# Store-completion semaphores for the softmax denominators split by staging buffer, with every wait on them recounted across the SP, Activation and Vector programs

A Trainium2 kernel in raw Bass, reviewed for correctness before it was run.

## The reference

~~~python
import numpy as np
import jax
import jax.numpy as jnp
def _softmax(x, axis=-1):
    return jax.nn.softmax(x, axis=axis)
def _gelu(x):
    return jax.nn.gelu(x, approximate=True)
def _silu(x):
    return jax.nn.silu(x)
def _sigmoid(x):
    return jax.nn.sigmoid(x)
def _layernorm(x, axis=-1, eps=1e-05):
    m = jnp.mean(x, axis=axis, keepdims=True)
    v = jnp.var(x, axis=axis, keepdims=True)
    return (x - m) / jnp.sqrt(v + eps)
def _scatter_add(tgt, idx, src, axis=0):
    return tgt.at[idx].add(src)
def _segment_sum(src, seg, n):
    return jax.ops.segment_sum(src, seg, n)
kernel_name = 'mk_seq_postln_d1_jaxref_r4_6f3937'
def setup_inputs(seed: int=0):
    np.random.seed(seed)
    _w = jnp.asarray
    def _L0_attn_setup():
        import jax, jax.numpy as jnp
        import numpy as np
        D_MODEL = 256
        N_HEADS = 16
        D_HIDDEN = 1024
        BATCH = 2
        N_CTX = 512
        def _split_heads(t, n_heads):
            B, S, D = t.shape
            return t.reshape(B, S, n_heads, D // n_heads).transpose(0, 2, 1, 3)
        key = jax.random.key(seed)
        ks = jax.random.split(key, 4)
        scale = 0.02
        x = jax.random.normal(ks[0], (BATCH, N_CTX, D_MODEL), dtype=jnp.float32)
        Wk = jax.random.normal(ks[1], (D_MODEL, D_MODEL), dtype=jnp.float32) * scale
        bk = jnp.zeros((D_MODEL,), dtype=jnp.float32)
        Wv = jax.random.normal(ks[2], (D_MODEL, D_HIDDEN), dtype=jnp.float32) * scale
        bv = jnp.zeros((D_HIDDEN,), dtype=jnp.float32)
        Wf = jax.random.normal(ks[3], (D_HIDDEN, D_MODEL), dtype=jnp.float32) * scale
        bf = jnp.zeros((D_MODEL,), dtype=jnp.float32)
        return {'x': x, 'Wk': Wk, 'bk': bk, 'Wv': Wv, 'bv': bv, 'Wf': Wf, 'bf': bf}
    _L0_attn_in = _L0_attn_setup()
    def _L0_ffn_setup():
        import jax, jax.numpy as jnp
        import numpy as np
        DIM = 256
        HIDDEN = 768
        SCALE = 1.0 / 127.0
        def _dequant(w_int, dtype):
            return w_int.astype(dtype) * jnp.asarray(SCALE, dtype)
        key = jax.random.key(seed)
        k_x, k_g, k_u, k_d = jax.random.split(key, 4)
        x = jax.random.normal(k_x, (4, 512, DIM), dtype=jnp.float32)
        w_gate = jax.random.randint(k_g, (HIDDEN, DIM), -127, 128, dtype=jnp.int32)
        w_up = jax.random.randint(k_u, (HIDDEN, DIM), -127, 128, dtype=jnp.int32)
        w_down = jax.random.randint(k_d, (DIM, HIDDEN), -127, 128, dtype=jnp.int32)
        return {'x': x, 'w_gate': w_gate, 'w_up': w_up, 'w_down': w_down}
    _L0_ffn_in = _L0_ffn_setup()
    _d = {'L0_attn_x': _L0_attn_in['x'], 'L0_attn_Wk': _L0_attn_in['Wk'], 'L0_attn_bk': _L0_attn_in['bk'], 'L0_attn_Wv': _L0_attn_in['Wv'], 'L0_attn_bv': _L0_attn_in['bv'], 'L0_attn_Wf': _L0_attn_in['Wf'], 'L0_attn_bf': _L0_attn_in['bf'], 'L0_ffn_w_gate': _L0_ffn_in['w_gate'], 'L0_ffn_w_up': _L0_ffn_in['w_up'], 'L0_ffn_w_down': _L0_ffn_in['w_down']}
    _x0 = _d['L0_attn_x']
    _d['L0_attn_x'] = jax.random.normal(jax.random.fold_in(jax.random.key(seed), 1), (8, 1024, 256), dtype=_x0.dtype)
    del _x0
    return _d
def reference(L0_attn_x, L0_attn_Wk, L0_attn_bk, L0_attn_Wv, L0_attn_bv, L0_attn_Wf, L0_attn_bf, L0_ffn_w_gate, L0_ffn_w_up, L0_ffn_w_down):
    def _L0_attn_ref(x, Wk, bk, Wv, bv, Wf, bf):
        import jax, jax.numpy as jnp
        import numpy as np
        D_MODEL = 256
        N_HEADS = 16
        D_HIDDEN = 1024
        BATCH = 2
        N_CTX = 512
        def _split_heads(t, n_heads):
            B, S, D = t.shape
            return t.reshape(B, S, n_heads, D // n_heads).transpose(0, 2, 1, 3)
        B, S, D = x.shape
        H = N_HEADS
        Q = _split_heads(x, H)
        K = _split_heads(x @ Wk + bk, H)
        V = _split_heads(x @ Wv + bv, H)
        causal = jnp.tril(jnp.ones((S, S), dtype=bool))
        mask = jnp.where(causal, 0.0, -jnp.inf).astype(x.dtype)
        scores = jnp.einsum('bhqd,bhkd->bhqk', Q, K) + mask
        attn = jax.nn.softmax(scores, axis=-1)
        o = jnp.einsum('bhqk,bhkd->bhqd', attn, V)
        o = o.transpose(0, 2, 1, 3).reshape(B, S, -1)
        return x + jax.nn.gelu(o, approximate=False) @ Wf + bf
    def _L0_ffn_ref(x, w_gate, w_up, w_down):
        import jax, jax.numpy as jnp
        import numpy as np
        DIM = 256
        HIDDEN = 768
        SCALE = 1.0 / 127.0
        def _dequant(w_int, dtype):
            return w_int.astype(dtype) * jnp.asarray(SCALE, dtype)
        wg = _dequant(w_gate, x.dtype)
        wu = _dequant(w_up, x.dtype)
        wd = _dequant(w_down, x.dtype)
        gate = jnp.einsum('bsd,hd->bsh', x, wg)
        up = jnp.einsum('bsd,hd->bsh', x, wu)
        h = jax.nn.silu(gate) * up
        return jnp.einsum('bsh,dh->bsd', h, wd)
    x = L0_attn_x
    x = _layernorm(x + _L0_attn_ref(x, L0_attn_Wk, L0_attn_bk, L0_attn_Wv, L0_attn_bv, L0_attn_Wf, L0_attn_bf), axis=-1)
    x = _layernorm(x + _L0_ffn_ref(x, L0_ffn_w_gate, L0_ffn_w_up, L0_ffn_w_down), axis=-1)
    return x
_drawn_inputs = setup_inputs
def setup_inputs(seed=0):
    import zlib
    import numpy as np
    out = dict(_drawn_inputs(seed))
    spreads = {'L0_attn_bk': (0.0, 0.8), 'L0_attn_bv': (0.0, 0.372), 'L0_attn_bf': (0.0, 0.1)}
    factors = {'L0_attn_Wk': 5.078, 'L0_attn_Wv': 4.415}
    for name, (base, spread) in spreads.items():
        noise = np.random.default_rng([zlib.crc32(name.encode()), seed]).standard_normal(out[name].shape)
        drawn = base * np.exp(spread * noise) if base else spread * noise
        out[name] = jnp.asarray(drawn.astype(out[name].dtype))
    for name, factor in factors.items():
        out[name] = (out[name] * factor).astype(out[name].dtype)
    return out
~~~

## The kernel before

This version failed with a semaphore race:

~~~text
SemaphoreRace: Activation (I-7745) waits for semaphore $153 den_stored >= 16, which can be met by SP (I-235) (incremented it to 16) and also by SP (I-375) (incremented it to 32): on hardware the wait may pass after either.
~~~

Parts that the change does not touch are left out, as marked.

~~~python
from contextlib import ExitStack
import concourse.bass as bass
from concourse import mybir
F32 = mybir.dt.float32
F32R = mybir.dt.float32r
BF16 = mybir.dt.bfloat16
F16 = mybir.dt.float16
I32 = mybir.dt.int32
ALU = mybir.AluOpType
ACT = mybir.ActivationFunctionType
AX = mybir.AxisListType
P = 128
BANK = 512
MASKED = -1.0e30
EPS = 1.0e-5
HSCALE = 0.125
SQ = 32
LN_EXP = "natural_log_exp_and_others"
QSCALE = 1.0 / 127.0
HSTEP = 64
SROWS = 48
SHROWS = 2
GT = tuple((0, u) for u in range(4)) + tuple((1, u) for u in range(8))
GS = ((2, 0), (3, 0), (0, 0), (1, 0), (4, 0), (5, 0), (6, 0), (7, 0), (4, 1), (5, 1), (6, 1), (7, 1))
NS = 12
DELAY = 20
BEHIND = 3
O0_AT = 7
O1_AT = 15
DEN_AT = 17
ALONE = 2
JOB_SLOTS = (4, 6, 8)
def walk(eng, steps, first, unroll, rounds, body):
# ... lines 34 to 38 left out
    for r in range(first + unroll * rounds, steps):
        body(r, 0)
def settle(eng, passed):
    eng.sem_inc(passed, 1)
def after(r, j, lag):
    return divmod(NS * r + j - lag, NS)
def build(nc, xT, x, Wk, bk, Wv, bv, Wf, bf, wg, wu, wd, out):
    B, D, S = xT.shape
    HV = Wv.shape[1]
    FH = wg.shape[1]
    DH = 16
    H = D // DH
    DV = HV // H
    DC = D // P
    HC = HV // P
    FC = FH // P
    NT = S // P
    PAIRS = B * H // 2
    U = BANK
    UT = U // P
    UNITS = B * S // U
    HPC = P // DH
    assert DH * 8 == P and DV * 2 == P and S == 2 * U and 3 * DH == SROWS and UT == 4
    qd = nc.dram_tensor("q_rows", (B, H, 3, DH, S), F32, kind="Internal").ap()
    kd = nc.dram_tensor("k_rows", (B, H, 3, DH, S), F32, kind="Internal").ap()
    vd = nc.dram_tensor("v_pairs", (PAIRS, NT, P, P), F32, kind="Internal").ap()
    od = nc.dram_tensor("o_heads", (B, HV, S), F32, kind="Internal").ap()
    sd = nc.dram_tensor("shifts", (PAIRS, P, SHROWS * 2 * NT), F32, kind="Internal").ap()
    dd = nc.dram_tensor("denominators", (PAIRS, 2, 2, BANK), F32, kind="Internal").ap()
    rd = nc.dram_tensor("reciprocals", (B, H, S), F32, kind="Internal").ap()
    with ExitStack() as ctx:
        def sb(name, shape, dt, c=ctx):
            return c.enter_context(nc.sbuf_tensor(name, shape, dt))
        def sem(name):
            return ctx.enter_context(nc.semaphore(name))
        ident32 = sb("ident32", [P, P], F32)
        causal = sb("causal", [P, BANK], BF16)
        ones = sb("ones", [P, SQ], F32)
        bk_sb = sb("bk_sb", [P, DC], F32)
        bv_sb = sb("bv_sb", [P, HC], F32)
# ... lines 79 to 88 left out
        RING = 4
        Q = [sb(f"q_stack{i}", [HSTEP + SROWS + SHROWS, S], F32R) for i in range(RING)]
        K = [sb(f"k_stack{i}", [HSTEP + SROWS + SHROWS, S], F32R) for i in range(RING)]
        V = [sb(f"v_pair{i}", [P, NT, P], F32) for i in range(RING)]
# ... lines 93 to 110 left out
        W = [sb(f"weights{t}", [P, 2, width_of(t)], F32, abctx) for t in range(NS)]
# ... lines 112 to 114 left out
        osb = [sb(f"o_pair{i}", [P, S], F32, abctx) for i in range(2)]
        den_sb = [sb(f"den_rows{i}", [P, BANK], F32, abctx) for i in range(2)]
        xt = sb("xt", [P, DC, U], F32, abctx)
        x_hi = sb("x_hi", [P, DC, U], F32R, abctx)
# ... lines 119 to 144 left out
        g = [g0, g1]
        xn = [xn0, xn1]
        sc = [ctx.enter_context(nc.psum_tensor(f"scores{i}", [P, 2, BANK], F32)) for i in range(2)]
        st = ctx.enter_context(nc.psum_tensor("scoresT", [P, 2, BANK], F32))
        oo = [ctx.enter_context(nc.psum_tensor(f"o_acc{i}", [P, BANK], F32)) for i in range(2)]
        a_banks = [sc[0][:, 0], sc[0][:, 1], sc[1][:, 0], sc[1][:, 1], st[:, 0]]
        s_wk_in = sem("wk_loaded")
        s_wv_in = sem("wv_loaded")
        s_bk = sem("bk_loaded")
        s_w_in = sem("other_weights_loaded")
        s_blank = sem("constants_blanked")
        s_const = sem("constants_ready")
        s_minus = sem("minus_ones_ready")
        s_krows = sem("k_shift_rows_loaded")
        s_w_hi = sem("weights_hi_ready")
        s_wkv = sem("wkv_split")
        s_wrest = sem("ffn_weights_ready")
        s_passed = {e: sem(f"passed_{e}") for e in ("sp", "pool", "pe", "dve")}
        s_xt = sem("xt_loaded")
        s_xhi = sem("x_hi_ready")
        s_xs = sem("x_split")
        s_job = sem("projection_ready")
        s_khi = sem("k_hi_ready")
        s_ks = sem("k_split")
        s_ev = sem("v_copied")
        s_qst = sem("q_stored")
        s_kst = sem("k_stored")
        s_vst = [sem(f"v_tile_stored{i}") for i in range(UT)]
        s_stack = [sem(f"stack_loaded{i}") for i in range(RING)]
        s_v = [sem(f"v_loaded{i}") for i in range(RING)]
        s_sc = sem("scores_ready")
        s_max = sem("max_ready")
        s_shp = sem("shift_parts_ready")
        s_shs = sem("shifts_transposed")
        s_shd = sem("shift_in_dram")
        s_shl = [sem(f"shift_rows_loaded{i}") for i in range(RING)]
        s_st = sem("scoresT_ready")
        s_w = sem("weights_made")
        s_sel = sem("weights_masked")
        s_pv = sem("weights_used")
        s_add1 = sem("sums_begun")
        s_add = sem("sums_made")
        s_den = sem("den_ready")
        s_dev = sem("den_copied")
        s_dst = sem("den_stored")
        s_dcl = sem("den_compact_loaded")
        s_rec = sem("reciprocals_ready")
        s_rst = sem("reciprocals_stored")
        s_oev = sem("o_copied")
        s_ost = [sem(f"o_stored{i}") for i in range(2)]
        s_g = [sem(f"g_loaded{i}") for i in range(2)]
        s_xn = [sem(f"xn_loaded{i}") for i in range(2)]
        s_dn = sem("den_wide_loaded")
        s_gn = sem("g_normalised")
        s_gelu = sem("gelu_done")
        s_wf = sem("wf_ready")
        s_x2 = sem("x_doubled")
        s_y = sem("y_pre_ready")
        s_bs = sem("stats_ready")
        s_mv = sem("mean_var_ready")
        s_lv = sem("lnvar_ready")
        s_r0 = sem("rstd0_ready")
        s_nw = sem("newton_chain")
        s_yn = sem("y_ready")
        s_zn = sem("z_ready")
        s_yt = sem("yT_ready")
        s_yh = sem("y_hi_ready")
        s_yl = sem("y_lo_ready")
        s_gu = sem("gate_up_ready")
        s_si = sem("silu_ready")
        s_h = sem("h_ready")
        s_hh = sem("h_hi_ready")
        s_hl = sem("h_lo_ready")
        s_dn_ps = sem("down_ready")
        s_z = sem("z_pre_ready")
        s_out = [sem(f"out_stored{i}") for i in range(2)]
        block = ctx.enter_context(nc.Block())
        JOBS = [("k", c, 0) for c in range(DC)] + [("v", i, hf) for i in range(UT) for hf in range(2)]
        NB = len(a_banks)
        NJ = len(JOBS)
        NV = NJ - DC
        SHARE = (range(0, 3), range(3, 6), range(6, 8), range(8, 10))
        GROUPS = PAIRS // 4
        def unit_beside(r, it):
            a = r // 4 + ALONE
            return a + it if a < UNITS else None
        def job_at(r, it, j):
            if unit_beside(r, it) is None or j not in JOB_SLOTS:
                return None
# ... lines 234 to 245 left out
        NM = masked(NS - 1)
        ADDS = (1, 2, 3, 7, 8, 9, 10, 11)
        NA = len(ADDS)
        def added(t):
            return sum(i <= t for i in ADDS)
        STEPS_B = PAIRS + 4
        LOOP_B = (STEPS_B, 4, 4, UNITS - ALONE - 2)
        STEPS_C = UNITS + 1
        LOOP_C = (STEPS_C, 3, 2, (UNITS - 6) // 2)
# ... lines 255 to 257 left out
        def _(sp):
            def load_x(a, first=False):
                if not first:
                    sp.wait_ge(s_xs, a)
                    settle(sp, s_passed["sp"])
                sp.dma_start(xt[:], xT[bass.ds(a // 2, 1), :, bass.ds(a % 2 * U, U)].rearrange(
                    "o (c p) t -> (o p) c t", p=P)).then_inc(s_xt, 16)
            def store_rows(rows, parts, stored, a):
                for m, split in enumerate(parts):
                    for c in range(DC):
                        sp.dma_start(rows[bass.ds(a // 2, 1), HPC * c:HPC * (c + 1), m, :, bass.ds(a % 2 * U, U)
                                          ].rearrange("o g d t -> (o g) d t"),
                                     split[:, c].bitcast(F32)).then_inc(stored, 16)
            def store_q(a):
                sp.wait_ge(s_xs, a + 1)
                settle(sp, s_passed["sp"])
                store_rows(qd, (x_hi, x_hi, x_lo), s_qst, a)
            def store_k(a):
                sp.wait_ge(s_ks, DC * (a + 1))
                settle(sp, s_passed["sp"])
                store_rows(kd, (k_hi, k_lo, k_hi), s_kst, a)
            def store_v(a, i):
                sp.wait_ge(s_ev, NV * a + 2 * (i + 1))
                settle(sp, s_passed["sp"])
                sp.dma_start(vd[bass.ds(a // 2 * HC, HC), bass.ds(a % 2 * UT + i, 1)].rearrange(
                    "h o t v -> (o t) h v"), vs[:, i].rearrange("t (h v) -> t h v", v=P)
                    ).then_inc(s_vst[i], 16)
            def load_stacks(r, it):
                n = r + RING * it
                slot = r % RING
                if r % 4 == 0:
                    for stored in (s_qst, s_kst):
                        sp.wait_ge(stored, 16 * 3 * DC * (min(r // 4 + 2, UNITS) + it))
                        settle(sp, s_passed["sp"])
                if r >= RING:
                    sp.wait_ge(s_st, NS * (n - RING + 1))
                    settle(sp, s_passed["sp"])
                for stack, rows in ((Q, qd), (K, kd)):
                    for h in range(2):
                        sp.dma_start(stack[slot][HSTEP * h:HSTEP * h + SROWS, :].bitcast(F32),
                                     rows.rearrange("b h m d t -> (b h) (m d) t")[bass.ds(2 * n + h, 1)].rearrange(
                                         "o r t -> (o r) t")).then_inc(s_stack[slot], 16)
            def load_v(r, it):
                n = r + RING * it
                slot = r % RING
                if r % 4 == 0:
                    for stored in s_vst:
                        sp.wait_ge(stored, 16 * (min(r // 4 + 2, UNITS) + it))
                        settle(sp, s_passed["sp"])
                if r >= RING:
                    sp.wait_ge(s_pv, NS * (n - RING + 1))
                    settle(sp, s_passed["sp"])
                sp.dma_start(V[slot][:], vd[bass.ds(n, 1)].rearrange("o k t v -> (o t) k v")
                             ).then_inc(s_v[slot], 16)
            def store_o(r, n):
                sp.wait_ge(s_oev, 2 * (n + 1))
                settle(sp, s_passed["sp"])
                sp.dma_start(od.rearrange("b h t -> (b h) t")[bass.ds(n * P, P), :],
                             osb[r % 2][:]).then_inc(s_ost[r % 2], 16)
            def move_shifts(r, n):
                sp.wait_ge(s_shs, n + 1)
                settle(sp, s_passed["sp"])
                sp.dma_start(sd[bass.ds(n, 1)].rearrange("o p c -> (o p) c"),
                             shiftT[:].rearrange("p m a -> p (m a)").bitcast(F32)).then_inc(s_shd, 16)
                sp.wait_ge(s_shd, 16 * (n + 1))
                settle(sp, s_passed["sp"])
                slot = r % RING
                for h in range(2):
                    for m in range(SHROWS):
                        row = HSTEP * h + SROWS + m
                        c0 = (2 * m + h) * NT
                        sp.dma_start(
                            Q[slot][row:row + 1, :].bitcast(F32).rearrange("o (u s q) -> o u s q", s=P // SQ, q=SQ),
                            sd[bass.ds(n, 1)].rearrange("o (s a) q -> o a s q", a=SQ)[:, c0:c0 + NT]
                        ).then_inc(s_shl[slot], 16)
            def store_den(r, n):
                sp.wait_ge(s_dev, n + 1)
                settle(sp, s_passed["sp"])
                sp.dma_start(dd[bass.ds(n, 1)].rearrange("o h c t -> (o h c) t"),
                             den_sb[r % 2][0:P:SQ, :]).then_inc(s_dst, 16)
            def load_den(i):
                sp.wait_ge(s_dst, 16 * 4 * (i + 1))
                settle(sp, s_passed["sp"])
                sp.dma_start(den_c[:], dd[bass.ds(4 * i, 4)].rearrange("n h c (p f) -> (n h c p) f", f=8 * S // P)
                             ).then_inc(s_dcl, 16)
            def store_rec(i):
                sp.wait_ge(s_rec, i + 1)
                settle(sp, s_passed["sp"])
                sp.dma_start(rd.rearrange("b h (p f) -> (b h p) f", f=8 * S // P)[bass.ds(P * i, P), :],
                             den_r[:]).then_inc(s_rst, 16)
            def attend(r, it):
                n = r + RING * it
                a, k = unit_beside(r, it), r % 4
                if r + 1 < PAIRS:
                    load_stacks(r + 1, it)
                if 3 <= r < PAIRS + 3:
                    store_o(r - 3, n - 3)
                if r % 4 == 0 and 8 <= r < 4 * GROUPS + 8:
                    store_rec(r // 4 - 2 + it)
                if a is not None:
                    if k == 0:
                        store_q(a)
                    if k == 1:
                        store_k(a)
                        store_v(a, 0)
                    if k == 2:
                        store_v(a, 1)
                    if k == 3:
                        store_v(a, 2)
                if 1 <= r <= PAIRS:
                    move_shifts(r - 1, n - 1)
                if 3 <= r < PAIRS + 3:
                    store_den(r - 3, n - 3)
                if r % 4 == 3 and 7 <= r < 4 * GROUPS + 7:
                    load_den((r - 7) // 4 + it)
                if a is not None:
                    if k == 2:
                        if r // 4 + ALONE + 1 < UNITS:
                            load_x(a + 1)
                    if k == 3:
                        store_v(a, 3)
                if r + 1 < PAIRS:
                    load_v(r + 1, it)
                if r == PAIRS - 1:
                    sp.wait_ge(s_job, NJ * UNITS)
                    sp.wait_ge(s_xs, UNITS)
                    sp.wait_ge(s_qst, 16 * 3 * DC * UNITS)
                    sp.wait_ge(s_kst, 16 * 3 * DC * UNITS)
                    for stored in s_vst:
                        sp.wait_ge(stored, 16 * UNITS)
                    for i in range(2):
                        sp.wait_ge(s_ost[i], 16 * (PAIRS // B // 2))
# ... lines 390 to 392 left out
            def load_g(r, it):
                b, t0 = unit_of(r, it)
                n = r + 2 * it
                if r >= 2:
                    sp.wait_ge(s_wf, UT * (n - 1))
                    settle(sp, s_passed["sp"])
                    sp.wait_ge(s_y, UT * (n - 1))
                    settle(sp, s_passed["sp"])
                sp.dma_start(g[r % 2][:], od[bass.ds(b, 1), :, t0:t0 + U].rearrange(
                    "o (c p) t -> (o p) c t", p=P)).then_inc(s_g[r % 2], 16)
                sp.dma_start(xn[r % 2][:], x[bass.ds(n * U, U), :].rearrange(
                    "(i p) d -> p i d", p=P)).then_inc(s_xn[r % 2], 16)
            def load_dn(r, it):
                b, t0 = unit_of(r, it)
                n = r + 2 * it
                if r >= 1:
                    sp.wait_ge(s_gn, HC * n)
                    settle(sp, s_passed["sp"])
                for h in range(2):
                    sp.dma_start(dn[DV * h:DV * (h + 1)], rd[bass.ds(b, 1), h:H:2, t0:t0 + U].rearrange(
                        "o c t -> (o c) t").partition_broadcast(DV)).then_inc(s_dn, 16)
            load_x(0, True)
            sp.dma_start(wk_in[:], Wk.rearrange("(c p) n -> p c n", p=P)).then_inc(s_wk_in, 16)
            sp.dma_start(wv_in[:], Wv.rearrange("(c p) n -> p c n", p=P)).then_inc(s_wv_in, 16)
            sp.dma_start(bk_sb[:], bk).then_inc(s_bk, 16)
            sp.dma_start(bv_sb[:], bv).then_inc(s_w_in, 16)
            sp.dma_start(bf_sb[:], bf.partition_broadcast(P)).then_inc(s_w_in, 16)
            sp.dma_start(wf_sb[:], Wf.rearrange("(c p) n -> p c n", p=P)).then_inc(s_w_in, 16)
            sp.dma_start(wi_in[0][:].rearrange("p (c n) -> p c n", c=DC),
                         wg.rearrange("(c p) n -> p c n", p=P)).then_inc(s_w_in, 16)
            sp.dma_start(wi_in[1][:].rearrange("p (c n) -> p c n", c=DC),
                         wu.rearrange("(c p) n -> p c n", p=P)).then_inc(s_w_in, 16)
            sp.dma_start(wi_in[2][:].rearrange("p (c n) -> p c n", c=FC),
                         wd.rearrange("(c p) n -> p c n", p=P)).then_inc(s_w_in, 16)
            sp.wait_ge(s_minus, 1)
            for i in range(RING):
                for h in range(2):
                    row = HSTEP * h + SROWS
                    sp.dma_start(K[i][row:row + SHROWS, :].bitcast(F32), minus[:]).then_inc(s_krows, 16)
            for a in range(ALONE):
                store_q(a)
                load_x(a + 1)
                store_k(a)
                if a == 1:
                    load_stacks(0, 0)
                for i in range(UT):
                    store_v(a, i)
            load_v(0, 0)
            walk(sp, *LOOP_B, attend)
            store_rec(GROUPS - 1)
            for i in range(2):
                sp.wait_ge(s_ost[i], 16 * PAIRS // 2)
            sp.wait_ge(s_dst, 16 * PAIRS)
            sp.wait_ge(s_rst, 16 * GROUPS)
            load_g(1, 0)
            def finish(r, it):
                n = r + 2 * it
                if r + 1 < UNITS:
                    load_dn(r + 1, it)
                if r + 2 < UNITS:
                    load_g(r + 2, it)
                if r >= 1:
                    sp.wait_ge(s_zn, UT * n)
                    settle(sp, s_passed["sp"])
                    sp.dma_start(out[bass.ds((n - 1) * U, U), :].rearrange("(i p) d -> p i d", p=P),
                                 z[(r - 1) % 2][:]).then_inc(s_out[(r - 1) % 2], 16)
            walk(sp, *LOOP_C, finish)
            for i in range(2):
                sp.wait_ge(s_out[i], 16 * UNITS // 2)
        @block.gpsimd
        def _(pool):
            pool.memset(ident32[:], 0.0).then_inc(s_blank, 1)
            pool.memset(causal[:], 0.0).then_inc(s_blank, 1)
            pool.wait_ge(s_blank, 2)
            pool.affine_select(out=ident32[:], in_=ident32[:], compare_op=ALU.not_equal, fill=1.0, base=0,
                               pattern=[[-1, P]], channel_multiplier=1).then_inc(s_const, 1)
            last = causal[:, BANK - P:BANK]
            pool.affine_select(out=last, in_=last, compare_op=ALU.is_ge, fill=MASKED, base=0,
                               pattern=[[-1, P]], channel_multiplier=1).then_inc(s_const, 1)
            def mask(t, rt, n):
                pool.wait_ge(s_w, NS * n + t + 1)
                settle(pool, s_passed["pool"])
                diag = W[t][:, :, 0:P]
                if t == 0:
                    if rt >= 2:
                        pool.wait_ge(s_den, n - 1)
                        settle(pool, s_passed["pool"])
                    pool.affine_select(out=acc0[rt % 2][:, :, 0:P], in_=diag, compare_op=ALU.is_ge, fill=0.0, base=0,
                                       pattern=[[0, 2], [1, P]], channel_multiplier=-1)
                pool.affine_select(out=diag, in_=diag, compare_op=ALU.is_ge, fill=0.0, base=0,
                                   pattern=[[0, 2], [1, P]], channel_multiplier=-1).then_inc(s_sel, 1)
            def add(t, rt, n):
                c, u = GT[t]
                w = width_of(t)
                acc = acc0[rt % 2] if c == 0 else acc1
                dst = acc[:, :, BANK - w:BANK]
                if is_diag(t):
# ... lines 490 to 530 left out
        def _(pe):
# ... lines 532 to 596 left out
            def weigh(t, r, rp, n, it):
# ... lines 598 to 612 left out
                e.then_inc(s_pv, 1)
            def denominators(rn, n):
                pe.wait_ge(s_oev, 2 * (n + 1))
                pe.wait_ge(s_add, NA * (n + 1))
                for h in range(2):
                    for c in range(2):
                        row = SQ * (2 * h + c)
                        e = mm(oo[1][row:row + SQ, :], ones[:], (acc0[rn % 2] if c == 0 else acc1)[:, h, :], True, True)
                e.then_inc(s_den, 1)
            def attend(r, it):
# ... lines 623 to 685 left out
                    wf_product(r, n, (0, 1))
                if r >= 1:
                    transpose_y(r - 1, n - 1)
                if r < UNITS:
                    wf_product(r, n, (2,))
                if r >= 1:
                    gate_up(r - 1, n - 1)
                if r < UNITS:
                    wf_product(r, n, (3,))
                if r >= 1:
                    down(n - 1)
            walk(pe, *LOOP_C, finish)
        @block.scalar
        def _(act):
            def copy(o, i):
                return nc.scalar.activation(o, i, ACT.Copy)
            act.preload_act_table_set(LN_EXP)
            def copy_v(j, a, bank, first=False):
                what, i, hf = JOBS[j]
                act.wait_ge(s_job, NJ * a + j + 1)
                if not first and hf == 0:
                    act.wait_ge(s_vst[i], 16 * a)
                copy(vs[:, i, BANK * hf:BANK * (hf + 1)], bank).then_inc(s_ev, 1)
            for a in range(ALONE):
                for j in range(DC, NJ):
                    copy_v(j, a, a_banks[(NJ * a + j) % NB], a == 0)
            act.wait_ge(s_wkv, 2)
            act.wait_ge(s_wrest, 3)
            act.wait_ge(s_const, 4)
            act.wait_ge(s_krows, 16 * 2 * RING)
            def exponent(t, rt, n):
                act.wait_ge(s_st, NS * n + t + 1)
                if rt >= 1:
                    act.wait_ge(s_pv, NS * (n - 1) + t + 1)
                    if t in (4, 5, 6):
                        act.wait_ge(s_add1, 2 * (n - 1) + (1 if t < 6 else 2))
                    else:
                        act.wait_ge(s_add, NA * (n - 1) + added(max(t, 1)))
                nc.scalar.activation(W[t][:, :, :], st[:, :, 0:width_of(t)], ACT.Exp).then_inc(s_w, 1)
            def copy_o(c, ro, n, it):
                act.wait_ge(s_pv, NS * n + (NS if c else 4))
                if c == 0 and ro >= 2:
                    act.wait_ge(s_ost[ro % 2], 16 * (ro // 2 + (RING // 2) * it))
                copy(osb[ro % 2][:, BANK * c:BANK * (c + 1)], oo[c][:]).then_inc(s_oev, 1)
            def copy_den(rn, n):
                act.wait_ge(s_den, n + 1)
                if rn >= 2:
                    act.wait_ge(s_dst, 16 * (n - 1))
                copy(den_sb[rn % 2][:], oo[1][:]).then_inc(s_dev, 1)
            def attend(r, it):
                n = r + RING * it
                for j in range(NS):
                    back, t = after(r, j, DELAY)
                    if 0 <= back < PAIRS:
                        exponent(t, back, n + back - r)
                    back, t = after(r, j, DELAY + O0_AT)
                    if 0 <= back < PAIRS and t == 0:
                        copy_o(0, back, n + back - r, it)
                    back, t = after(r, j, DELAY + O1_AT)
                    if 0 <= back < PAIRS and t == 0:
                        copy_o(1, back, n + back - r, it)
                    back, t = after(r, j, DELAY + DEN_AT + 1)
                    if 0 <= back < PAIRS and t == 0:
                        copy_den(back, n + back - r)
                    i = job_at(r, it, j - 1)
                    if i is not None and i >= DC:
                        copy_v(i, unit_beside(r, it), oo[0][:])
            walk(act, *LOOP_B, attend)
            def gelus(r, n):
                for c in range(HC):
                    act.wait_ge(s_gn, HC * n + c + 1)
                    nc.scalar.activation(g[r % 2][:, c], g[r % 2][:, c], ACT.Gelu,
                                         bias=bv_sb[:, c:c + 1]).then_inc(s_gelu, 1)
            gate_ps = [st[:, 0], oo[0][:]]
            gelus(0, 0)
            def finish(r, it):
                n = r + 2 * it
                if r >= 1:
                    m = n - 1
                    act.wait_ge(s_yt, m + 1)
                    for c in range(DC):
                        copy(y_hi[:, c], sc[1][:, c]).then_inc(s_yh, 1)
                    for f in range(FC + 1):
                        if f < FC:
                            act.wait_ge(s_gu, FC * m + f + 1)
                            nc.scalar.activation(sg[f % 2][:], gate_ps[f % 2], ACT.Silu,
                                                 scale=QSCALE).then_inc(s_si, 1)
                        if f > 0:
                            if f == 1 and r >= 2:
                                act.wait_ge(s_dn_ps, UT * m)
                            act.wait_ge(s_h, FC * m + f)
                            copy(h_hi[:, f - 1], h32[(f - 1) % 2][:]).then_inc(s_hh, 1)
                if r + 1 < UNITS:
                    gelus(r + 1, n + 1)
                a0, a1 = (0 if r < UNITS else UT), (2 * UT if r >= 1 else UT)
                act.preload_act_table_set(LN_EXP)
                act.wait_ge(s_mv, n + 1)
                nc.scalar.activation(lnvar[:, a0:a1], mv[:, a0:a1, 1], ACT.Ln, bias=eps_sb[:]).then_inc(s_lv, 1)
                act.wait_ge(s_lv, n + 1)
                nc.scalar.activation(rstd0[:, a0:a1], lnvar[:, a0:a1], ACT.Exp, scale=-0.5).then_inc(s_r0, 1)
            walk(act, *LOOP_C, finish)
        @block.vector
        def _(dve):
            v = nc.vector
            v.memset(ones[:], 1.0).then_inc(s_const, 1)
            v.memset(eps_sb[:], EPS).then_inc(s_const, 1)
            v.memset(minus[:], -1.0).then_inc(s_minus, 1)
            def split_weights(k, hi, lo, landed, loaded):
# ... lines 794 to 832 left out
            def top(j, r, n):
# ... lines 834 to 836 left out
                if kc == 0 and u >= 4:
                    v.tensor_reduce(part[r % 2][:, u - 4, :], sc[j % 2][:, :, 0:w], AX.X, ALU.max).then_inc(s_max, 1)
                    return
                settle(dve, s_passed["dve"])
                if kc == 1:
                    dve.wait_ge(s_max, NS * n + GS.index((u, 0)) + 1)
                    settle(dve, s_passed["dve"])
                for h in range(2):
                    e = v.tensor_tensor_reduce(
# ... lines 846 to 858 left out
            def shift_turn(r, n):
                dve.wait_ge(s_shp, 2 * n + 2)
                if r >= 1:
                    dve.wait_ge(s_shd, 16 * n)
                settle(dve, s_passed["dve"])
                v.transpose(shiftT[:].rearrange("p m a -> p (m a)").bitcast(F32),
                            shift_parts[:].rearrange("p m a -> p (m a)").bitcast(F32)).then_inc(s_shs, 1)
            def begin_sum(rt, n):
                dve.wait_ge(s_w, NS * n + 6)
                if rt >= 1:
                    dve.wait_ge(s_den, n)
                v.tensor_tensor(acc1[:], W[4][:], W[5][:], ALU.add).then_inc(s_add1, 1)
            def carry_sum(n):
                dve.wait_ge(s_w, NS * n + 7)
                dve.wait_ge(s_add1, 2 * n + 1)
                v.tensor_tensor(acc1[:], acc1[:], W[6][:], ALU.add).then_inc(s_add1, 1)
            def reciprocals(i, first):
                dve.wait_ge(s_dcl, 16 * (i + 1))
                if not first:
                    dve.wait_ge(s_rst, 16 * i)
                v.reciprocal(den_r[:], den_c[:]).then_inc(s_rec, 1)
            def attend(r, it):
                n = r + RING * it
                a, k = unit_beside(r, it), r % 4
                for j in range(NS):
                    if j == 0 and 1 <= r <= PAIRS:
                        shift_hi(r - 1, n - 1)
                    if r < PAIRS:
                        top(j, r, n)
                    if j == 0 and 1 <= r <= PAIRS:
                        shift_lo(r - 1, n - 1)
                    if j == 1 and 1 <= r <= PAIRS:
                        shift_turn(r - 1, n - 1)
                    back, t = after(r, j, DELAY)
                    if 0 <= back < PAIRS and t == 6:
                        begin_sum(back, n + back - r)
                    if 0 <= back < PAIRS and t == 7:
                        carry_sum(n + back - r)
                    i = job_at(r, it, j - 1)
                    if i is not None and i < DC:
                        k_part1(a, i, oo[0][:])
                        k_part2(a, i, oo[0][:])
                    if a is not None and k == 3 and r // 4 + ALONE + 1 < UNITS:
                        if j == 8:
                            x_part1(a + 1)
                        if j == 9:
                            x_part2(a + 1)
                    if j == 10 and k == 3 and 7 <= r < 4 * GROUPS + 7:
                        reciprocals((r - 7) // 4 + it, r == 7)
            walk(dve, *LOOP_B, attend)
            for i in range(2):
                dve.wait_ge(s_ost[i], 16 * PAIRS // 2)
            dve.wait_ge(s_dst, 16 * PAIRS)
            wf_ps, yt_ps, dn_ps = (sc[i][:].rearrange("p h n -> p (h n)") for i in (0, 1, 1))
            up_ps = [st[:, 1], oo[1][:]]
            def statistics(i, src, made_, count):
                dve.wait_ge(made_, count)
                return v.bn_stats(stats[:, i], src)
            def finish(r, it):
                n = r + 2 * it
                w, f0 = r < UNITS, r >= 1
                def add_x(tiles):
                    for i in tiles:
                        dve.wait_ge(s_wf, UT * n + (i | 1) + 1)
                        v.tensor_tensor(y_pre[:, i], wf_ps[:, D * i:D * (i + 1)], xn[r % 2][:, i],
                                        ALU.add).then_inc(s_y, 1)
                if f0:
                    m = n - 1
                    for c in range(DC):
                        dve.wait_ge(s_yh, DC * m + c + 1)
                        v.tensor_tensor(y_lo[:, c], yt_ps[:, BANK * c:BANK * (c + 1)],
                                        y_hi[:, c].bitcast(F32), ALU.subtract).then_inc(s_yl, 1)
                if w:
                    dve.wait_ge(s_xn[r % 2], 16 * (r // 2 + it + 1))
                    v.scalar_tensor_tensor(xn[r % 2][:], xn[r % 2][:], 2.0,
                                           bf_sb[:].unsqueeze(1).to_broadcast([P, UT, D]),
                                           ALU.mult, ALU.add).then_inc(s_x2, 1)
                    dve.wait_ge(s_x2, n + 1)
                    if r > 0:
                        dve.wait_ge(s_yn, UT * n)
                    add_x((0, 1))
                if f0:
                    if r >= 2:
                        dve.wait_ge(s_zn, UT * m)
                    for f in range(FC):
                        dve.wait_ge(s_si, FC * m + f + 1)
                        if r >= 2 or f >= 2:
                            dve.wait_ge(s_hl, FC * m + f - 1)
                        v.scalar_tensor_tensor(h32[f % 2][:], up_ps[f % 2], QSCALE * HSCALE, sg[f % 2][:],
                                               ALU.mult, ALU.mult).then_inc(s_h, 1)
                if w:
                    add_x((2, 3))
                if w:
                    for i in range(UT):
                        statistics(i, y_pre[:, i], s_y, UT * n + i + 1).then_inc(s_bs, 1)
                if f0:
                    for i in range(UT):
# ... lines 956 to 963 left out
                dve.wait_ge(s_bs, done + a1 - a0)
                settle(dve, s_passed["dve"])
                for a in range(a0, a1):
                    e = v.bn_aggr(mv[:, a], stats[:, a])
# ... lines 968 to 991 left out
def kernel(**inputs):
# ... lines 993 to 1007 left out
    args = [nc.dram_tensor(f"in_{n}", v.shape, mybir.dt.from_np(v.dtype), kind="ExternalInput").ap()
            for n, v in arrays.items()]
    out = nc.dram_tensor("out", (x.shape[0] * x.shape[1], x.shape[2]), F32, kind="ExternalOutput").ap()
# ... lines 1011 to 1014 left out
~~~

## The change

The denominators of each head pair are staged in one of two `den_sb` buffers and stored to DRAM, so two stores can be in flight together. The change gives each buffer its own completion semaphore, `s_dst[r % 2]`, so that a count names exactly one store. The Activation engine's reuse wait, the batched load of four pairs and the end-of-phase waits are rewritten as per-buffer counts, with `it` passed into `copy_den` for the rolled loop.

~~~diff
--- before.py
+++ after.py
@@ -185,9 +185,9 @@
         s_add1 = sem("sums_begun")
         s_add = sem("sums_made")
         s_den = sem("den_ready")
         s_dev = sem("den_copied")
-        s_dst = sem("den_stored")
+        s_dst = [sem(f"den_stored{i}") for i in range(2)]
         s_dcl = sem("den_compact_loaded")
         s_rec = sem("reciprocals_ready")
         s_rst = sem("reciprocals_stored")
         s_oev = sem("o_copied")
@@ -333,12 +333,13 @@
             def store_den(r, n):
                 sp.wait_ge(s_dev, n + 1)
                 settle(sp, s_passed["sp"])
                 sp.dma_start(dd[bass.ds(n, 1)].rearrange("o h c t -> (o h c) t"),
-                             den_sb[r % 2][0:P:SQ, :]).then_inc(s_dst, 16)
+                             den_sb[r % 2][0:P:SQ, :]).then_inc(s_dst[r % 2], 16)
             def load_den(i):
-                sp.wait_ge(s_dst, 16 * 4 * (i + 1))
-                settle(sp, s_passed["sp"])
+                for stored in s_dst:
+                    sp.wait_ge(stored, 16 * 2 * (i + 1))
+                    settle(sp, s_passed["sp"])
                 sp.dma_start(den_c[:], dd[bass.ds(4 * i, 4)].rearrange("n h c (p f) -> (n h c p) f", f=8 * S // P)
                              ).then_inc(s_dcl, 16)
             def store_rec(i):
                 sp.wait_ge(s_rec, i + 1)
@@ -441,9 +442,10 @@
             walk(sp, *LOOP_B, attend)
             store_rec(GROUPS - 1)
             for i in range(2):
                 sp.wait_ge(s_ost[i], 16 * PAIRS // 2)
-            sp.wait_ge(s_dst, 16 * PAIRS)
+            for i in range(2):
+                sp.wait_ge(s_dst[i], 16 * PAIRS // 2)
             sp.wait_ge(s_rst, 16 * GROUPS)
             load_g(1, 0)
             def finish(r, it):
                 n = r + 2 * it
@@ -726,12 +728,12 @@
                 act.wait_ge(s_pv, NS * n + (NS if c else 4))
                 if c == 0 and ro >= 2:
                     act.wait_ge(s_ost[ro % 2], 16 * (ro // 2 + (RING // 2) * it))
                 copy(osb[ro % 2][:, BANK * c:BANK * (c + 1)], oo[c][:]).then_inc(s_oev, 1)
-            def copy_den(rn, n):
+            def copy_den(rn, n, it):
                 act.wait_ge(s_den, n + 1)
                 if rn >= 2:
-                    act.wait_ge(s_dst, 16 * (n - 1))
+                    act.wait_ge(s_dst[rn % 2], 16 * (rn // 2 + (RING // 2) * it))
                 copy(den_sb[rn % 2][:], oo[1][:]).then_inc(s_dev, 1)
             def attend(r, it):
                 n = r + RING * it
                 for j in range(NS):
@@ -745,9 +747,9 @@
                     if 0 <= back < PAIRS and t == 0:
                         copy_o(1, back, n + back - r, it)
                     back, t = after(r, j, DELAY + DEN_AT + 1)
                     if 0 <= back < PAIRS and t == 0:
-                        copy_den(back, n + back - r)
+                        copy_den(back, n + back - r, it)
                     i = job_at(r, it, j - 1)
                     if i is not None and i >= DC:
                         copy_v(i, unit_beside(r, it), oo[0][:])
             walk(act, *LOOP_B, attend)
@@ -907,9 +909,10 @@
                         reciprocals((r - 7) // 4 + it, r == 7)
             walk(dve, *LOOP_B, attend)
             for i in range(2):
                 dve.wait_ge(s_ost[i], 16 * PAIRS // 2)
-            dve.wait_ge(s_dst, 16 * PAIRS)
+            for i in range(2):
+                dve.wait_ge(s_dst[i], 16 * PAIRS // 2)
             wf_ps, yt_ps, dn_ps = (sc[i][:].rearrange("p h n -> p (h n)") for i in (0, 1, 1))
             up_ps = [st[:, 1], oo[1][:]]
             def statistics(i, src, made_, count):
                 dve.wait_ge(made_, count)
~~~

## The check

The check is the build for the chip, then a run in the instruction-level simulator with its race detector on. The run must end, and the outputs must be finite and agree with the reference within bounds. The ways it can end:

A. it passes
B. a data race: two accesses to the same memory (SBUF, PSUM or DRAM) that nothing orders, a PSUM bank conflict among them
C. a semaphore race: a wait that different increments can meet, or an increment or clear that is not ordered with a wait and can change what the wait sees
D. deadlock or hang: instructions wait on each other for ever, whether the build finds the cycle, the simulator stops, or the run times out
E. NaN or inf turns up in an output or on the way
F. wrong values: finite, but they differ from the reference by more than the check allows
G. a read of memory that was never written or still holds another tile's data, or an access out of bounds
H. the build refuses the kernel: no space, an operand or instruction that the hardware rules do not allow, or a check of the builder such as low-precision accumulation
I. the chip stops the program with an error

## The review, before the run

**The reported race.** `store_den` now increments `s_dst[r % 2]`. `copy_den` waits for `16 * (rn // 2 + (RING // 2) * it)`. For pair 2+4·it that is 16·(1+2·it), for 3+4·it the same, and for 4+4·it it is 16·(2+2·it). Each equals the number of earlier stores from that buffer. The store of each of these pairs needs `s_dev` from the copy behind the wait, and before the store of a pair 5+4·it SP itself has waited in `load_den` for the earlier stores, so one store per semaphore is in flight. The ambiguity is closed.

**`load_den`.** At r=7, it=0 it wants 32 on both semaphores, covering pairs 0,2 and 1,3. Pair 4's store is already issued on `s_dst[0]`. It was issued after `s_dev >= 5`, and the matching copy had waited for 32, so it cannot stand in for pair 2. Later trips count the same way: 64 covers pairs 0 to 7. The closing waits of `16 * PAIRS // 2` = 512 are 32 stores each.

**Which r the rolled loop uses.** `LOOP_B = (STEPS_B, 4, 4, UNITS - ALONE - 2)` is 68 steps, first 4, unroll 4, 12 rounds. The visible tail starts at `first + unroll * rounds` = 52. The middle of `walk` is hidden, but `n = r + RING * it` makes the loop bodies r=4..7, it=0..11. The old message agrees. A static count from the first denominator store to the second is about 43 SP instructions, yet they were I-235 and I-375. The extra hundred fits register arithmetic, so r=4 is already inside the loop. Every guard on r must therefore be right for r=4..7 on all trips.

- `copy_den` runs with rn=r-3, so rn=1..4. `if rn >= 2` drops the wait for rn=1 on every trip. At it=1 the copy of pair 5 overwrites `den_sb[1]` without waiting for pair 3's store. An indirect order probably exists: `load_den(0)` waits for that store, DVE's `reciprocals(0)` waits for `s_dcl`, DVE's j=11 maximum follows, and PE needs that maximum before its scores at j=1 of the next step and then `denominators`. This depends on hidden PE order, so a data race is possible here.
- `store_rec` is guarded by `r % 4 == 0 and 8 <= r`. In the loop only r=4 is a multiple of 4, and it fails `8 <= r`. No reciprocal store is issued in any of the 12 trips.
- `reciprocals((r - 7) // 4 + it, r == 7)` passes `first=True` on every trip, so DVE never waits for `s_rst` in the loop and overwrites `den_r` freely.

**Counts after the loop.** `s_rec` is 12 and `s_rst` is 0. At r=52 SP runs `store_rec(11)`; `s_rec >= 12` holds and `s_rst` becomes 16. At r=55 `load_den(12)` needs 416 per semaphore, which 26 stores each supply. DVE then runs `reciprocals(12, False)` and executes `dve.wait_ge(s_rst, 16 * i)`, that is 192. Only 16 has arrived. The next store, `store_rec(12)` at r=56, waits for `s_rec >= 13`, which needs this same DVE instruction. DVE and SP wait on each other, and PE and Activation stall behind them. This is the place that deserves the least trust. The earlier run stopped around pair 2, so it never reached this point.

**Found safe.**
- `den_c` reuse: SP's `move_shifts` waits on `s_shs`, which DVE signals after its earlier `reciprocals`.
- `copy_o`: ro=r-2 is at least 2 in the loop, so its guard always holds.
- `exponent` and `begin_sum`: their pair indices are also at least 2, so `rt >= 1` is constant.
- Shapes: 4·2·2·8 rows of 64 fill 128 partitions in `load_den`, and `rd` uses the same layout.
- Instruction legality: the change adds no operand form, and the preceding version built.
- Numerics: nothing changes; if the run could end, most rows of `rd` would be unwritten.

Chances: A 3%, B 11%, C 7%, D 73%, E 1%, F 1%, G 2%, H 1%, I 1%.

Forecast: D

## The result

The version deadlocked.

~~~text
DeadlockException: Deadlock detected!
simulate(): machine quiescent with 10 timeline(s) still parked — deadlock:
  core 0 I-10388: parked on SemWait { wait: SyncWait { sync_type: semaphore, id: 157, ant_name: Some("reciprocals_stored"), wait_mode: sem_ge_imm, wait_value: Some(192), wait_reg: None }, receive_overhead_ns: 7 }
  core 0 I-10390: parked on DeviceAcquire { device: Engine { engine: DVE, component: WAIT_STAGE }, role: OTHER, parts: DeviceParts { mask: 65535, mode: 0 } }
  core 0 I-2021: parked on SemWait { wait: SyncWait { sync_type: semaphore, id: 146, ant_name: Some("weights_made"), wait_mode: sem_ge_imm, wait_value: Some(656), wait_reg: None }, receive_overhead_ns: 8 }
  core 0 I-4822: parked on DeviceAcquire { device: Engine { engine: PE, component: WAIT_STAGE }, role: OTHER, parts: DeviceParts { mask: 65535, mode: 0 } }
  core 0 I-4822: parked on SemWait { wait: SyncWait { sync_type: semaphore, id: 137, ant_name: Some("max_ready"), wait_mode: sem_ge_imm, wait_value: Some(672), wait_reg: None }, receive_overhead_ns: 29 }
  core 0 I-4823: parked on DeviceAcquire { device: Engine { engine: PE, component: WAIT_STAGE }, role: OTHER, parts: DeviceParts { mask: 65535, mode: 0 } }
  core 0 I-4825: parked on DeviceAcquire { device: Engine { engine: PE, component: WAIT_STAGE }, role: OTHER, parts: DeviceParts { mask: 65535, mode: 0 } }
  core 0 I-8343: parked on SemWait { wait: SyncWait { sync_type: semaphore, id: 145, ant_name: Some("scoresT_ready"), wait_mode: sem_ge_imm, wait_value: Some(655), wait_reg: None }, receive_overhead_ns: 4 }
  core 0 I-871: parked on SemWait { wait: SyncWait { sync_type: semaphore, id: 156, ant_name: Some("reciprocals_ready"), wait_mode: sem_ge_imm, wait_value: Some(13), wait_reg: None }, receive_overhead_ns: 0 }
  Core 0: DVE waits for SP, SP waits for DVE.
  The program has branches, so an instruction said to be still to come may never run.
  Core 0: DVE is stuck at I-10388 (Reciprocal, kernel.py:881): reciprocals_stored (Sem157) is 16 and must be >= 192. SP I-872 (DMACopy, kernel.py:347) would add 16, but comes 1 instruction after I-871, where SP is stuck; 3 more instructions would add to it.
  Core 0: SP is stuck at I-871 (EventSemaphore, just before kernel.py:347): reciprocals_ready (Sem156) is 12 and must be >= 13. DVE I-10388 (Reciprocal, kernel.py:881) would add 1, but DVE is stuck at it; 3 more instructions would add to it.
[cut]
~~~

## The repair

A later version passed the same check. Against the failing version:

~~~diff
--- before.py
+++ after.py
@@ -243,19 +243,19 @@
             return u >= 4 * c
         def masked(t):
             return sum(is_diag(i) for i in range(t + 1))
         NM = masked(NS - 1)
         ADDS = (1, 2, 3, 7, 8, 9, 10, 11)
         NA = len(ADDS)
         def added(t):
             return sum(i <= t for i in ADDS)
         STEPS_B = PAIRS + 4
-        LOOP_B = (STEPS_B, 4, 4, UNITS - ALONE - 2)
+        LOOP_B = (STEPS_B, 8, 4, UNITS - ALONE - 3)
         STEPS_C = UNITS + 1
         LOOP_C = (STEPS_C, 3, 2, (UNITS - 6) // 2)
         def unit_of(r, it):
             return r // 2 + it, (r % 2) * U
         @block.sync
         def _(sp):
             def load_x(a, first=False):
                 if not first:
                     sp.wait_ge(s_xs, a)
~~~

## Why

**The fault.** `LOOP_B = (STEPS_B, 4, 4, UNITS - ALONE - 2)` rolls the attention steps from r=4. With B=8, S=1024 and H=16, there are 64 pairs, 16 units and 16 groups, so the tuple is (68, 4, 4, 12). The body is built for r=4 to 7 and reused for 12 trips, with `n = r + RING * it`. The visible tail of `walk` begins at 4 + 48 = 52.

Two guards test r, and their answer must change between the first of these steps and the later ones:

- `if r % 4 == 0 and 8 <= r < 4 * GROUPS + 8:` guards `store_rec`. In the rolled body only r=4 is a multiple of 4, and it fails `8 <= r`. No trip stores reciprocals.
- `reciprocals((r - 7) // 4 + it, r == 7)` passes `first` as True on every trip. The wait on `s_rst` is therefore missing from the whole loop, so the absent stores go unnoticed.

**The arithmetic of the message.** The loop gives `reciprocals(0)` to `reciprocals(11)`, so `s_rec` is 12 and `s_rst` is 0. In the tail, r=52 runs `store_rec(11)`, whose wait for 12 passes, and `s_rst` becomes 16.

DVE then reaches r=55, slot j=10, which calls `reciprocals(12, False)` and waits for 16·12 = 192. Only the tail has `first` False, and 192 means i=12, so this is the parked I-10388. SP has finished its step 55 and is one step further on, at r=56. There `store_rec(12)` waits for `s_rec >= 13`, which is I-871.

DVE waits for SP's stores, and SP's next store waits for the reciprocal at which DVE is stuck. Even without that cycle the count falls short. SP has I-872 and three more stores left, so `s_rst` could reach 80 at most, against 192 here and 256 in `sp.wait_ge(s_rst, 16 * GROUPS)`.

The other parked entries fit a stall behind DVE. `max_ready` 672 is 12·56, the maximum of j=11 in step 55, which DVE would issue just after the blocked reciprocal.

**The repair.** One line changes: `LOOP_B = (STEPS_B, 8, 4, UNITS - ALONE - 3)`.

- `first` = 8 runs steps 4 to 7 outside the loop, so `r == 7` is true once only.
- The body is now r=8 to 11. At r=8 the guard holds and `store_rec(it)` is issued. At r=11 `reciprocals(1 + it, False)` waits for 16·(1+it), which that store supplies.
- The drop to 11 rounds keeps the tail at 8 + 44 = 52.

The stores are now 11 in the loop, 4 in the tail and `store_rec(GROUPS - 1)`, which makes 16. This cures the fault: the missing stores now happen.

**What is unrelated.** The `s_dst` split does not cause the deadlock. `LOOP_B` and both guards are the same in the version before it, whose run stopped first at the `den_stored` wait.

**Not settled.** Most of `walk` is left out; the counts of 12 and 16 and the one-line repair agree with the reading above. In the failing loop `copy_den` also skipped its reuse wait for rn=1. Whether other waits ordered that overwrite is not shown. With first = 8, rn in the rolled body is 5 to 8 and the wait is present on every trip.

## On a chip

The fault would hang a chip as well: the waits in the code need more increments of `s_rst` than the program can ever give, and that owes nothing to the simulator. The Trainium skill's page "Debugging Trainium Hangs" lists an unsatisfiable set of semaphore waits as a cause of hangs, and such a run ends in the execution timeout; this kernel was not run on a chip.

## The review in hindsight

The review named the fault, its place and its letter. The deciding step was to leave the changed lines and ask which r the rolled body is built for: "Every guard on r must therefore be right for r=4..7 on all trips." Evaluating `8 <= r` and `r == 7` at those values gave no store and no wait on `s_rst` in any trip.

Carrying the counts into the tail then gave 12, 16, 192 and 13, the numbers the tool printed.

It described the end as a mutual wait. It could have added that the remaining stores bring `s_rst` only to 80, so 192 was out of reach under any order of the two engines.

Its other suspicion, the dropped wait for rn=1, was rightly marked as resting on PE code that is left out. The message as printed names no race, which fits the indirect order it proposed but does not prove it.

## What to carry to other kernels

When a loop is rolled so that one body stands for many trips, evaluate every guard on the static index for each body index, and ask whether the answer also holds for every later trip. Steps where a guard's answer differs from that of the later trips, such as a "first time" step or the steps before a "from step 8 on", must be kept out of the rolled body, or the guard rewritten so that its answer holds for every trip. Then total the increments of each semaphore over prologue, loop and tail, and compare them with the largest wait. After a repair of an early failure, go through the unchanged code that the earlier run never reached.
